# A change to a kernel

A Trainium2 kernel in raw Bass. Each change is traced through the code before it is run; then its result is given, and at the end why.

## The inputs

From the reference program:

~~~python
kernel_name = 'mk_seq_preln_d1_jaxref_r8_bb622b'
_drawn_inputs = setup_inputs
def setup_inputs(seed: int=0):
    np.random.seed(seed)
    _w = jnp.asarray
    def _L0_attn_setup():
        import jax, jax.numpy as jnp
        import numpy as np
        B, S, D, H = (4, 256, 128, 16)
        HD = D // H
        LN_EPS = 1e-05
        KERN_EPS = 1e-06
        def kernel_func(q, k):
            scores = jnp.einsum('bhqd,bhkd->bhqk', q, k) / jnp.sqrt(jnp.asarray(HD, q.dtype))
            w = jax.nn.relu(scores)
            return w / (jnp.sum(w, axis=-1, keepdims=True) + KERN_EPS)
        key = jax.random.key(seed)
        k1, k2, k3 = jax.random.split(key, 3)
        scale = 1.0 / np.sqrt(D)
        return {'x': jax.random.normal(k1, (B, S, D), dtype=jnp.float32), 'w_qkv': jax.random.normal(k2, (D, 3 * D), dtype=jnp.float32) * scale, 'w_out': jax.random.normal(k3, (D, D), dtype=jnp.float32) * scale, 'b_out': jnp.zeros((D,), dtype=jnp.float32), 'gamma': jnp.ones((D,), dtype=jnp.float32), 'beta': jnp.zeros((D,), dtype=jnp.float32)}
    _L0_attn_in = _L0_attn_setup()
    def _L0_ffn_setup():
        import jax, jax.numpy as jnp
        import numpy as np
        INPUT_SIZE = 128
        OUTPUT_SIZE = 128
        key = jax.random.key(seed)
        kx, kt, kp, ktn, kpn = jax.random.split(key, 5)
        x = jax.random.normal(kx, (8, 256, INPUT_SIZE), dtype=jnp.float32)
        theta = jax.random.normal(kt, (INPUT_SIZE, OUTPUT_SIZE), dtype=jnp.float32) * 0.02
        phi = jax.random.normal(kp, (INPUT_SIZE, OUTPUT_SIZE), dtype=jnp.float32) * 0.02
        theta_noise = jax.random.normal(ktn, (INPUT_SIZE, OUTPUT_SIZE), dtype=jnp.float32) * 0.01
        phi_noise = jax.random.normal(kpn, (INPUT_SIZE, OUTPUT_SIZE), dtype=jnp.float32) * 0.01
        return {'x': x, 'theta': theta, 'phi': phi, 'theta_noise': theta_noise, 'phi_noise': phi_noise}
    _L0_ffn_in = _L0_ffn_setup()
    _d = {'L0_attn_x': _L0_attn_in['x'], 'L0_attn_w_qkv': _L0_attn_in['w_qkv'], 'L0_attn_w_out': _L0_attn_in['w_out'], 'L0_attn_b_out': _L0_attn_in['b_out'], 'L0_attn_gamma': _L0_attn_in['gamma'], 'L0_attn_beta': _L0_attn_in['beta'], 'L0_ffn_theta': _L0_ffn_in['theta'], 'L0_ffn_phi': _L0_ffn_in['phi'], 'L0_ffn_theta_noise': _L0_ffn_in['theta_noise'], 'L0_ffn_phi_noise': _L0_ffn_in['phi_noise']}
    _x0 = _d['L0_attn_x']
    _d['L0_attn_x'] = jax.random.normal(jax.random.fold_in(jax.random.key(seed), 1), (1, 2048, 128), dtype=_x0.dtype)
    del _x0
    return _d
def setup_inputs(seed=0):
    import zlib
    import numpy as np
    out = dict(_drawn_inputs(seed))
    spreads = {'L0_attn_b_out': (0.0, 0.1), 'L0_attn_gamma': (1.0, 0.2), 'L0_attn_beta': (0.0, 0.1)}
    factors = {'L0_ffn_theta': 8.0, 'L0_ffn_theta_noise': 8.0}
    for name, (base, spread) in spreads.items():
        noise = np.random.default_rng([zlib.crc32(name.encode()), seed]).standard_normal(out[name].shape)
        drawn = base * np.exp(spread * noise) if base else spread * noise
        out[name] = jnp.asarray(drawn.astype(out[name].dtype))
    for name, factor in factors.items():
        out[name] = (out[name] * factor).astype(out[name].dtype)
    return out
~~~

## The kernel

This version passes the check below. Parts that the changes do not touch are left out, as marked.

~~~python
import math
from contextlib import ExitStack
import concourse.bass as bass
from concourse import mybir
F32 = mybir.dt.float32
F32R = mybir.dt.float32r
ALU = mybir.AluOpType
ACT = mybir.ActivationFunctionType
P = 128
S, D, H = 2048, 128, 16
HD = D // H
NT = S // P
TPC = 4
NC = NT // TPC
CW = TPC * P
G = 4
HPG = H // G
VW = 32
STEPS = G * NT
W_STEPS = 4
WARM_UP = 7
PSUM_PAIRS = 3
LAG = 2
FIRST_BOTH_LATE = ((4, 11, 13, 15), (3, 8, 10, 12, 14), (3, 5, 10, 12), (5, 8, 13))
DVE_BOTH_LATE = ((), (), (7,), (11,))
BOTH_LATE = ((3, 7, 11, 13, 15), (3, 5, 6, 8, 9, 11, 15), (3, 7, 11, 15), (3, 7, 11, 15))
LN_EPS = 1e-5
DEN_EPS = 1e-6 * math.sqrt(HD)
TWO_PI = 2 * math.pi
ROUND = 1.5 * 2.0**23
TWO_PI_PARTS = (6.28125, 0.0019340515136718750, TWO_PI - 6.28125 - 0.0019340515136718750)
PI_BELOW = 3.1415925
NORM_SEQ = 2
POST_SEQ = 7
class Own:
    def __init__(self, engine, sem, base=0):
        self.engine, self.sem, self.base, self.n = engine, sem, base, 0
    def later(self, instruction):
        self.n += 1
        instruction.then_inc(self.sem, 1)
    def wait(self):
        self.engine.wait_ge(self.sem, self.base + self.n)
    def __call__(self, instruction):
        self.later(instruction)
        self.wait()
def block_kernel(nc, x, w_qkv, w_out, b_out, gamma, beta, theta, phi, theta_noise, phi_noise, out):
# ... lines 47 to 49 left out
    with ctx:
        def sb(name, shape, dt=F32):
            return ctx.enter_context(nc.sbuf_tensor(name, shape, dt))
        def sem(name):
            return ctx.enter_context(nc.semaphore(name))
# ... lines 55 to 82 left out
        pv_dram = nc.dram_tensor("pv_dram", [G, HPG, VW, CW], F32).ap()
        inverse_dram = nc.dram_tensor("inverse_dram", [H, CW], F32).ap()
# ... lines 85 to 87 left out
        x1 = sb("x1", [P, TPC, D])
        x1T = sb("x1T", [P, CW])
        sq = sb("sq", [P, TPC, 2, D])
# ... lines 91 to 110 left out
        eps_dram = nc.dram_tensor("eps_dram", [NT, P], F32).ap()
        stats_p = sb("stats_p", [P, TPC, 6])
        mv_p = sb("mv_p", [P, TPC, 2])
        iv_p = sb("iv_p", [P, 2, TPC])
# ... lines 115 to 117 left out
        sc = [ctx.enter_context(nc.psum_tensor(f"sc{i}", [P, 2, CW], F32)) for i in range(PSUM_PAIRS)]
        pv = [ctx.enter_context(nc.psum_tensor(f"pv{i}", [P, CW], F32)) for i in range(2)]
# ... lines 120 to 183 left out
        scale_loaded = sem("scale_loaded")
        oT_three = sem("oT_three")
        o_zero = sem("o_zero")
        norm_own = sem("norm_own")
        normed = sem("normed")
        oT_done = sem("oT_done")
        oT_ready = sem("oT_ready")
        proj_done = sem("proj_done")
        y_ready = sem("y_ready")
        post_own = [sem("post_own0"), sem("post_own1")]
        iv_ready = [sem("iv_ready0"), sem("iv_ready1")]
        rs_ready = sem("rs_ready")
        x1_ready = sem("x1_ready")
        mean_back = sem("mean_back")
        x1T_done = sem("x1T_done")
        x1T_ready = sem("x1T_ready")
        ffn_done = sem("ffn_done")
        sq_ready = sem("sq_ready")
        sum_ready = sem("sum_ready")
        mag_ready = sem("mag_ready")
        x2_ready = sem("x2_ready")
        stored = sem("stored")
        means_own = sem("means_own")
        means_ready = sem("means_ready")
        wout_centred = sem("wout_centred")
        bias_centred = sem("bias_centred")
        x_tail_centred = sem("x_tail_centred")
        tail_ready = sem("tail_ready")
        scaled_done = sem("scaled_done")
        eps_ready = sem("eps_ready")
        tail_var = sem("tail_var")
        tail_std = sem("tail_std")
        tail_own = [sem("tail_own0"), sem("tail_own1")]
        def k_turn(c):
            return (4, 1, 2, 3)[c]
        def chunk(c):
            return bass.ds(c * TPC, TPC)
        class Part:
            def __init__(self, j, half=None):
                self.j, self.half = j, half
                self.n = j if half is None else j + half
                self.lo, self.tiles = (0, TPC) if half is None else (2 * half, 2)
                self.own = (post_own[half or 0], POST_SEQ * (0 if half else j))
                if half is None:
                    self.o_bank = self.y_bank = pv[1]
                    self.x1_bank = pv[0]
                else:
                    self.pv_bank, self.o_bank = sc[half][:, 0, :], sc[half][:, 1, :]
                    self.y_bank = sc[2][:, half, :]
                    self.x1_bank = self.pv_bank
            def sl(self):
                return slice(self.lo, self.lo + self.tiles)
            def cols(self):
                return slice(self.lo * P, (self.lo + self.tiles) * P)
            def all(self):
                return range(self.lo, self.lo + self.tiles)
            def rows(self):
                return bass.ds(self.j * TPC + self.lo, self.tiles)
            def pieces(self):
                if self.half is None:
                    return [(2 * self.j + i, range(2 * i, 2 * i + 2), pv[1]) for i in range(2)]
                return [(2 * (self.j + self.half) + i, range(self.lo + i, self.lo + i + 1), bank)
                        for i, bank in enumerate((self.o_bank, self.y_bank))]
        def pair_bank(c, s, late):
            return (2 * (STEPS * c + s) + late) % PSUM_PAIRS
        def act_takes_both(c, s):
            return s % NT in (BOTH_LATE if c else FIRST_BOTH_LATE)[s // NT]
        def dve_takes_both(c, s):
            return c == 0 and s % NT in DVE_BOTH_LATE[s // NT]
        def row(v, d):
            return v[:, :].unsqueeze(1).to_broadcast([P, d, D])
        with nc.Block() as block:
            @block.sync
            def _(sp):
                def replicate_q(c, g):
                    for j in range(4):
                        src = q_lo if j % 2 else q_hi
                        sp.dma_start(
                            q_rep[j:P:4, g, :].bitcast(F32),
                            src[32 * g:32 * g + 32, bass.ds(c * CW, CW)].bitcast(F32),
                        ).then_inc(q_loaded[g], 16)
                def replicate_k(g, lo, n, done, parts=range(4)):
                    for j in parts:
                        src = k_lo if j // 2 else k_hi
                        sp.dma_start(
                            k_rep[j:P:4, g, lo:lo + n].bitcast(F32),
                            src[32 * g:32 * g + 32, lo:lo + n].bitcast(F32),
                        ).then_inc(done, 16)
                def store(part):
                    sp.wait_ge(x2_ready, part.n + 1 if part.half is None else part.j + 2 * part.half + 2)
                    sp.dma_start(out_v[:, part.rows(), :], x2[:, part.sl(), :]).then_inc(stored, 16)
                def save_values(c, g):
                    m = G * c + g
                    sp.wait_ge(pv_out, m + 1)
                    if g == 0 and c > 0:
                        sp.wait_ge(raw_loaded, 16 * c)
                        sp.wait_ge(sums_loaded, 16 * c)
                    sp.dma_start(pv_dram[g].rearrange("i v q -> (i v) q"), pv_sb[:, :]).then_inc(pv_saved, 16)
# ... lines 282 to 296 left out
                def next_queries(c, g):
                    if c == 0:
                        sp.wait_ge(q_lo_ready, c + 2)
                    for s in scores:
                        sp.wait_ge(s, STEPS * c + NT * (g + 1))
                    replicate_q(c + 1, g)
                sp.dma_start(x_sb[:, 0:2, :], x_v[:, 0:2, :]).then_inc(x_loaded[0], 16)
# ... lines 304 to 345 left out
            def _(pool):
# ... lines 347 to 354 left out
                def pad_v(g):
                    heads = slice(HPG * g, HPG * (g + 1))
                    nc.gpsimd.memset(v_sb[:, :, heads, HD + 1:VW], 0.0).then_inc(v_pad, 1)
                pad_v(0)
                def means(c):
                    return mv[:, chunk(c), 0:1].to_broadcast([P, TPC, D])
                def normalise_x(c):
                    pool.wait_ge(rstd_ready, c + 1)
                    nc.gpsimd.tensor_tensor(xn[:, chunk(c), :], x_sb[:, chunk(c), :],
                                            means(c), ALU.subtract).then_inc(centred, 1)
                    pool.wait_ge(centred, c + 1)
                    nc.gpsimd.tensor_tensor(xn[:, chunk(c), :], xn[:, chunk(c), :],
                                            rstd[:, chunk(c)].unsqueeze(2).to_broadcast([P, TPC, D]),
                                            ALU.mult).then_inc(xn_ready, 1)
                pool.wait_ge(q_lo_ready, 1)
                pool.wait_ge(var_ready, NC)
                for g in range(1, G):
                    pad_v(g)
                pool.wait_ge(rstd_ready, NC)
                nc.gpsimd.tensor_tensor(eps_std[:, :], var_eps[:, :], rstd[:, :], ALU.mult).then_inc(std_ready, 1)
                pool.wait_ge(std_ready, 1)
                nc.gpsimd.tensor_scalar(eps_std[:, :], eps_std[:, :], DEN_EPS, None,
                                        ALU.mult).then_inc(eps_std_ready, 1)
                pool.wait_ge(eps_std_ready, 1)
                pool.wait_ge(angles_ready, 1)
# ... lines 380 to 394 left out
                def scale_o(c, groups):
                    rows = slice(0, HPG * HD * groups)
                    pool.wait_ge(raw_loaded, 16 * (c + 1))
                    pool.wait_ge(scale_loaded, 16 * (c + 1))
                    if c > 0:
                        pool.wait_ge(proj_done, c)
                    nc.gpsimd.tensor_tensor(oT[rows, :], o_raw[rows, :], o_scale[rows, :],
                                            ALU.mult).then_inc(oT_ready if groups == G else oT_three, 1)
                def mean_again(part):
                    pool.wait_ge(x1_ready, part.n + 1)
                    nc.gpsimd.tensor_tensor(x2[:, part.sl(), :], x1[:, part.sl(), :],
                                            mv[:, part.rows(), 0:1].to_broadcast([P, part.tiles, D]),
                                            ALU.add).then_inc(mean_back, 1)
                def finish(part):
                    mean_again(part)
                    for n, tiles, _ in part.pieces():
                        sl = slice(tiles.start, tiles.stop)
                        pool.wait_ge(sq_ready, n + 1)
                        nc.gpsimd.tensor_tensor(mag[:, sl, :], sq[:, sl, 0, :], sq[:, sl, 1, :],
                                                ALU.add).then_inc(sum_ready, 1)
                    pool.wait_ge(mag_ready, 2 * part.n + 2)
                    pool.wait_ge(mean_back, part.n + 1)
                    nc.gpsimd.tensor_tensor(x2[:, :, :], x2[:, :, :], mag[:, :, :], ALU.add).then_inc(x2_ready, 1)
                def centred_tail():
# ... lines 419 to 425 left out
                    nc.gpsimd.tensor_tensor(wout_tail[:, 1, :], wout_tail[:, 0, :], gamma_b[:, :],
                                            ALU.mult).then_inc(tail_ready, 1)
                    pool.wait_ge(bias_centred, 1)
                    nc.gpsimd.tensor_tensor(x_tail[:, 0, :, :], xn[:, last, :], row(bias_tail, TPC),
                                            ALU.add).then_inc(x_tail_centred, 1)
                    pool.wait_ge(x_tail_centred, 1)
                    nc.gpsimd.tensor_tensor(x_tail[:, 1, :, :], x_tail[:, 0, :, :], row(gamma_b, TPC),
                                            ALU.mult).then_inc(tail_ready, 1)
                nc.gpsimd.memset(eps_col[:, :], LN_EPS).then_inc(eps_ready, 1)
                scale_o(0, G)
                finish(Part(0))
# ... lines 437 to 448 left out
            def _(act):
                def root(c):
                    act.wait_ge(var_ready, c + 1)
                    nc.scalar.activation(rstd[:, chunk(c)], inv_var[:, chunk(c)], ACT.Sqrt).then_inc(rstd_ready, 1)
                def take_xT(c):
                    act.wait_ge(xT_done, c + 2)
                    nc.scalar.copy(xT[:, c * CW:(c + 1) * CW], xT_bank[c]).then_inc(xT_ready, 1)
                def take_k(c):
                    act.wait_ge(k_done, k_turn(c))
                    nc.scalar.copy(k_hi[:, c * CW:(c + 1) * CW], k_bank[c]).then_inc(k_hi_ready, 1)
                def take_q(c):
                    act.wait_ge(q_done, c + 1)
                    nc.scalar.copy(q_hi[:, c * CW:(c + 1) * CW], q_bank[c]).then_inc(q_hi_ready, 1)
                def take_v(c):
                    act.wait_ge(v_done, c + 1)
                    act.wait_ge(var_ready, c + 1)
                    nc.scalar.activation(v_sb[:, chunk(c), :, HD],
                                         inv_var[:, chunk(c)].unsqueeze(2).to_broadcast([P, TPC, H]), ACT.Sqrt)
                    for t in range(TPC):
                        n = c * TPC + t
                        last = nc.scalar.activation(v_sb[:, n, :, 0:HD],
                                                    v_bank[c][:, t * P:(t + 1) * P].rearrange("p (h d) -> p h d", h=H),
                                                    ACT.Copy, scale=inv_var[:, n:n + 1])
                    last.then_inc(v_ready, 1)
                def take_head(head, bank, n, ready, cols):
                    act.wait_ge(rep_done, n + 1)
                    nc.scalar.copy(head[:, cols], bank[:, cols]).then_inc(ready, 1)
                act.dma_start(x_sb[:, 2:TPC, :], x_v[:, 2:TPC, :]).then_inc(x_second, 16)
                act.wait_ge(ident_ready, 1)
                nc.scalar.activation(spare_act[:, :], ident[:, 0:1], ACT.Sqrt)
                for half in range(2):
                    act.wait_ge(xT_done, half + 1)
                    cols = slice(half * 2 * P, (half + 1) * 2 * P)
                    nc.scalar.copy(xT[:, cols], xT_bank[0][:, half, 0:2 * P]).then_inc(xT_ready, 1)
                take_xT(1)
                take_head(q_head, pv[0][:, :], 0, q_head_ready, slice(0, CW))
                take_head(k_head, sc[2][:, 1, :], 1, k_head_ready, slice(0, CW))
                take_v(0)
                def relu_step(c, s):
                    early, late = sc[pair_bank(c, s, 0)], sc[pair_bank(c, s, 1)]
                    act.wait_ge(scores[0], STEPS * c + s + 1)
                    none = dve_takes_both(c, s)
                    nc.scalar.activation(w_buf[:, s % W_STEPS, 0, :], early[:, 0, :],
                                         ACT.Relu).then_inc(relu[0], 2 if none else 1)
                    if none:
                        return
                    act.wait_ge(scores[1], STEPS * c + s + 1)
                    n = 2 if act_takes_both(c, s) else 1
                    nc.scalar.activation(w_buf[:, s % W_STEPS, 2:2 + n, :], late[:, 0:n, :],
                                         ACT.Relu).then_inc(relu[0], 1)
                def take_pv(m, bank):
                    act.wait_ge(pv_done, m + 1)
                    act.wait_ge(pv_saved, 16 * m)
                    nc.scalar.copy(pv_sb[:, :], bank[:, :]).then_inc(pv_out, 1)
                def trig():
                    act.wait_ge(angles_ready, 1)
                    nc.scalar.activation(ffn_w[:, :, :], angles[:, 0:2, :], ACT.Sin).then_inc(trig_done, 1)
                def sine_table():
                    nc.scalar.activation(spare_act[:, :], ident[:, 0:1], ACT.Sin)
                def sqrt_table():
                    nc.scalar.activation(spare_act[:, :], rstd[:, 0:1], ACT.Sqrt)
                def take_oT(part):
                    last = slice((G - 1) * HPG * HD, P)
                    act.wait_ge(oT_done, part.half + 1)
                    nc.scalar.copy(oT[last, part.cols()],
                                   part.o_bank[last, 0:part.tiles * P]).then_inc(oT_ready, 1)
                def post_root(part):
                    act.wait_ge(iv_ready[0], part.n + 1)
                    nc.scalar.activation(rs_p[:, part.sl()], iv_p[:, 0, part.sl()], ACT.Sqrt).then_inc(rs_ready, 1)
                def take_x1T(part):
                    act.wait_ge(x1T_done, part.n + 1)
                    nc.scalar.copy(x1T[:, part.cols()], part.x1_bank[:, 0:part.tiles * P]).then_inc(x1T_ready, 1)
                def square(part, i):
                    n, tiles, bank = part.pieces()[i]
                    act.wait_ge(ffn_done, n + 1)
                    nc.scalar.activation(sq[:, tiles.start:tiles.stop, :, :].rearrange("p t c d -> p (t c d)"),
                                         bank[:, 0:len(tiles) * 2 * D], ACT.Square).then_inc(sq_ready, 1)
                def magnitude(part, i):
                    n, tiles, _ = part.pieces()[i]
                    if i == 0:
                        act.wait_ge(iv_ready[1], part.n + 1)
                    act.wait_ge(sum_ready, n + 1)
                    for t in tiles:
                        last = nc.scalar.activation(mag[:, t, :], mag[:, t, :], ACT.Sqrt, scale=iv_p[:, 1, t:t + 1])
                    last.then_inc(mag_ready, 1)
                def after_pass(j):
                    part = Part(j)
                    return [((1, 4), lambda: post_root(part)), ((1, 13), lambda: take_x1T(part)),
                            ((2, 5), lambda: square(part, 0)), ((2, 9), lambda: square(part, 1)),
                            ((2, 13), lambda: magnitude(part, 0)), ((3, 5), lambda: magnitude(part, 1))]
                def run_pass(c, hooks):
                    for g in range(G):
                        for k in range(NT):
                            relu_step(c, NT * g + k)
                            if k == 1 and not c == g == 0:
                                take_pv(G * c + g - 1, pv[(g + 1) % 2])
                            for at, hook in hooks:
                                if at == (g, k):
                                    hook()
                run_pass(0, [((0, 0), lambda: take_k(1)), ((0, 1), lambda: take_xT(2)),
                             ((0, 2), lambda: take_v(1)), ((0, 3), lambda: take_k(2)), ((0, 4), lambda: take_xT(3)),
                             ((0, 5), lambda: take_k(3)), ((0, 6), lambda: take_k(0)), ((0, 7), lambda: take_q(0)),
                             ((0, 8), lambda: take_v(2)), ((0, 10), lambda: take_v(3)),
                             ((0, 12), lambda: root(0)), ((0, 12), lambda: root(1)),
                             ((0, 13), lambda: root(2)), ((0, 13), lambda: root(3)),
                             ((1, 8), lambda: take_q(1)), ((2, 8), lambda: take_q(2)),
                             ((3, 8), lambda: take_q(3)), ((2, 7), sine_table), ((2, 14), trig), ((3, 11), sqrt_table)])
                for c in range(1, NC):
                    run_pass(c, after_pass(c - 1))
                halves = [Part(NC - 1, 0), Part(NC - 1, 1)]
                act.wait_ge(pv_done, G * NC)
                act.wait_ge(pv_saved, 16 * (G * NC - 1))
                for part in halves:
                    nc.scalar.copy(pv_sb[:, part.cols()], pv[1][:, part.cols()]).then_inc(pv_out, 1)
                def tail_root(part):
                    act.wait_ge(tail_var, part.half + 1)
                    nc.scalar.activation(std_p[:, part.sl()], mv_p[:, part.sl(), 1], ACT.Sqrt,
                                         bias=eps_col[:, :]).then_inc(tail_std, 1)
                act.wait_ge(eps_ready, 1)
                for stage in (take_oT, tail_root, take_x1T):
                    for part in halves:
                        stage(part)
                for stage in (square, magnitude):
                    for part in halves:
                        stage(part, 0)
                        stage(part, 1)
            @block.vector
            def _(dve):
                own = Own(dve, ln_own)
                rows = Own(dve, rows_own)
                nc.vector.memset(averager[:, :], 1 / D).then_inc(averager_ready, 1)
                dve.wait_ge(ident_ready, 1)
                nc.vector.tensor_reduce(low_rows[:, 0:1], ident[:, :].rearrange("p (a j) -> p a j", j=2)[:, :, 1],
                                        mybir.AxisListType.X, ALU.add)
                rows(nc.vector.tensor_reduce(low_rows[:, 1:2], ident[:, :].rearrange("p (a j) -> p a j", j=4)[:, :, 2:4],
                                             mybir.AxisListType.XY, ALU.add))
                rows(nc.vector.tensor_scalar_mul(low_rows[:, :], low_rows[:, :], -1.0))
                def statistics(c):
                    dve.wait_ge(x_loaded[c], 16)
                    for t in range(c * TPC, (c + 1) * TPC):
                        if t == 2:
                            dve.wait_ge(x_second, 16)
                        last = nc.vector.bn_stats(stats[:, t, :], x_sb[:, t, :])
                    last.then_inc(stats_own, 1)
                def variance(c):
                    dve.wait_ge(stats_own, c + 1)
                    for t in range(c * TPC, (c + 1) * TPC):
                        last = nc.vector.bn_aggr(mv[:, t, :], stats[:, t, :])
                    own(last)
                    own(nc.vector.tensor_scalar_add(var_eps[:, chunk(c)], mv[:, chunk(c), 1], LN_EPS))
                    nc.vector.reciprocal(inv_var[:, chunk(c)], var_eps[:, chunk(c)]).then_inc(var_ready, 1)
                def low_part(lo, hi, hi_ready, lo_ready, c, bank, turn):
                    cols = slice(c * CW, (c + 1) * CW)
                    dve.wait_ge(hi_ready, turn)
                    nc.vector.tensor_tensor(lo[:, cols], bank, hi[:, cols].bitcast(F32),
                                            ALU.subtract).then_inc(lo_ready, 1)
                def take_k(c):
                    low_part(k_lo, k_hi, k_hi_ready, k_lo_ready, c, k_bank[c], k_turn(c))
                def take_q(c):
                    low_part(q_lo, q_hi, q_hi_ready, q_lo_ready, c, q_bank[c], c + 1)
                def low_rows_of(out, head, bank, n, ready, cols):
                    dve.wait_ge(ready, 1)
                    nc.vector.scalar_tensor_tensor(out=out[:, cols], in0=head[:, cols].bitcast(F32),
                                                   scalar=low_rows[:, n:n + 1], in1=bank[:, cols], op0=ALU.mult, op1=ALU.add).then_inc(rep_ready, 1)
                def take_weights():
                    centred_w = sc[2][:, 1, 0:3 * D].rearrange("p (h c d) -> p c h d", h=H, c=3)
                    dve.wait_ge(w_centred, 1)
                    for n in range(2):
                        nc.vector.tensor_copy(w_rep[:, n, :].rearrange("p (h d j) -> p h d j", h=HPG, j=4),
                                              centred_w[:, n, 0:HPG].unsqueeze(3).to_broadcast([P, HPG, HD, 4])
                                              ).then_inc(w_rep_ready, 1)
                    nc.vector.tensor_copy(w3[:, :, :].rearrange("p c (h d) -> p c h d", h=H),
                                          centred_w).then_inc(w3_ready, 1)
# ... lines 622 to 627 left out
                low_rows_of(k_rep[:, 0, 0:CW], k_head, sc[2][:, 1, :], 1, k_head_ready, slice(P, CW))
                def relu_step(c, s):
                    early, late = sc[pair_bank(c, s, 0)], sc[pair_bank(c, s, 1)]
                    both = act_takes_both(c, s)
                    dve.wait_ge(scores[0], STEPS * c + s + 1)
                    nc.vector.tensor_scalar(w_buf[:, s % W_STEPS, 1, :], early[:, 1, :],
                                            0.0, None, ALU.max).then_inc(relu[1], 2 if both else 1)
                    if not both:
                        dve.wait_ge(scores[1], STEPS * c + s + 1)
                        n = 0 if dve_takes_both(c, s) else 1
                        nc.vector.tensor_scalar(w_buf[:, s % W_STEPS, 2 + n:4, :], late[:, n:2, :],
                                                0.0, None, ALU.max).then_inc(relu[1], 1)
                def normalise(half, bank, tiles):
                    own = Own(dve, norm_own, NORM_SEQ * half)
                    n = tiles.stop - tiles.start
# ... lines 643 to 650 left out
                    nc.vector.tensor_tensor(
                        o_sb[:, tiles, (G - 1) * HPG * HD:].rearrange("p t (i d) -> p t i d", i=HPG),
                        pvT[:, :, :, 0:HD], den[:, tiles, :].unsqueeze(3).to_broadcast([P, n, HPG, HD]),
                        ALU.mult).then_inc(normed, 1)
                def invert_sums(c, groups):
                    rows = slice(0, HPG * HD * groups)
                    own = Own(dve, inverse_own, c)
                    dve.wait_ge(sums_loaded, 16 * (c + 1))
                    if c > 0:
                        dve.wait_ge(inverse_saved, 16 * c)
                    dve.wait_ge(eps_loaded, 16 * NC)
                    own(nc.vector.tensor_tensor(sums[rows, :], sums[rows, :], eps_spread[rows, c, :], ALU.add))
                    nc.vector.reciprocal(inverse[rows, :], sums[rows, :]).then_inc(inverse_ready, 1)
                def trig_angles(own):
                    both = angles[:, 0:2, :]
                    def add_noise():
                        dve.wait_ge(angles_loaded, 64)
                        own(nc.vector.tensor_tensor(both, both, angles[:, 2:4, :], ALU.add))
                    def in_turns():
                        nc.vector.tensor_scalar(turns[:, 0, :], angles[:, 0, :], 1 / TWO_PI, 0.25, ALU.mult, ALU.add)
                        own(nc.vector.tensor_scalar(turns[:, 1, :], angles[:, 1, :], 1 / TWO_PI, None, ALU.mult))
                    def whole_turns():
                        own(nc.vector.tensor_scalar_add(turns[:, :, :], turns[:, :, :], ROUND))
                        own(nc.vector.tensor_scalar_add(turns[:, :, :], turns[:, :, :], -ROUND))
                    def subtract(part):
                        own(nc.vector.scalar_tensor_tensor(out=both, in0=turns[:, :, :], scalar=-part, in1=both,
                                                           op0=ALU.mult, op1=ALU.add))
                    def clamp():
                        own(nc.vector.tensor_scalar_add(angles[:, 0, :], angles[:, 0, :], math.pi / 2))
                        nc.vector.tensor_scalar(both, both, PI_BELOW, -PI_BELOW, ALU.min,
                                                ALU.max).then_inc(angles_ready, 1)
                    return [add_noise, in_turns, whole_turns,
                            *(lambda part=part: subtract(part) for part in TWO_PI_PARTS), clamp]
                def residual(part):
                    if part.j == 0:
                        dve.wait_ge(consts_loaded, 64)
                        dve.wait_ge(xb_ready, 2 * NC - 1)
                    dve.wait_ge(proj_done, part.n + 1)
                    nc.vector.tensor_tensor(
                        y[:, part.sl(), :],
                        part.y_bank[:, 0:part.tiles * P].rearrange("p (t d) -> p t d", t=part.tiles),
                        xn[:, part.rows(), :], ALU.add).then_inc(y_ready, 1)
                    dve.wait_ge(y_ready, part.n + 1)
                def post_stats(part, src):
                    for t in part.all():
                        last = nc.vector.bn_stats(stats_p[:, t, :], src[:, t, :])
                    part.chain(last)
                def post_inverse(part, norm):
                    nc.vector.memset(spare[:, :], 0.0)
                    for t in part.all():
                        last = nc.vector.bn_aggr(mv_p[:, t, :], stats_p[:, t, :])
                    part.chain(last)
                    part.chain(nc.vector.tensor_scalar_add(iv_p[:, norm, part.sl()], mv_p[:, part.sl(), 1], LN_EPS))
                    nc.vector.reciprocal(iv_p[:, norm, part.sl()],
                                         iv_p[:, norm, part.sl()]).then_inc(iv_ready[norm], 1)
                def times_gamma(part, piece):
                    for t in part.all()[2 * piece:2 * piece + 2]:
                        last = nc.vector.scalar_tensor_tensor(out=y[:, t, :], in0=y[:, t, :], scalar=mv_p[:, t, 0:1],
                                                              in1=gamma_b[:, :], op0=ALU.subtract, op1=ALU.mult)
                    if piece == 1:
                        part.chain.later(last)
                def first_residual(part, piece):
                    dve.wait_ge(rs_ready, part.n + 1)
                    part.chain.wait()
                    for t in part.all()[2 * piece:2 * piece + 2]:
                        last = nc.vector.scalar_tensor_tensor(
                            out=x1[:, t, :], in0=y[:, t, :], scalar=rs_p[:, t:t + 1],
                            in1=x_sb[:, bass.ds(part.j * TPC + t, 1), :].rearrange("p o d -> p (o d)"),
                            op0=ALU.mult, op1=ALU.add)
                    if piece == 1:
                        last.then_inc(x1_ready, 1)
                        dve.wait_ge(x1_ready, part.n + 1)
                def centre_ffn_w():
                    dve.wait_ge(means_done, 1)
                    nc.vector.tensor_copy(eps_T[:, :], pv[0][0:NT, 2 * D:2 * D + P]).then_inc(eps_T_ready, 1)
                    both = ffn_w[:, :, :].rearrange("p c d -> p (c d)")
                    nc.vector.tensor_tensor(both, both, pv[0][:, 0:2 * D], ALU.subtract).then_inc(ffn_w_ready, 1)
                def start_chain(part):
                    part.chain = Own(dve, *part.own)
                    return part
                def after_pass(j):
                    part = start_chain(Part(j))
                    return [((0, 7), lambda: invert_sums(j, G)),
                            ((0, 13), lambda: residual(part)), ((0, 15), lambda: post_stats(part, y)),
                            ((1, 3), lambda: post_inverse(part, 0)), ((1, 5), lambda: times_gamma(part, 0)),
                            ((1, 6), lambda: times_gamma(part, 1)), ((1, 8), lambda: first_residual(part, 0)),
                            ((1, 9), lambda: first_residual(part, 1)), ((1, 11), lambda: post_stats(part, x1)),
                            ((1, 15), lambda: post_inverse(part, 1)),
                            ((3, 15), lambda: dve.wait_ge(x2_ready, part.n + 1))]
                def run_pass(c, hooks):
                    for g in range(G):
                        for k in range(NT):
                            relu_step(c, NT * g + k)
                            for at, hook in hooks:
                                if at == (g, k):
                                    hook()
# ... lines 747 to 756 left out
                def tail_means():
                    own = Own(dve, means_own)
                    nc.vector.tensor_reduce(row_means[:, 0:1], wout_sb[:, :], mybir.AxisListType.X, ALU.add)
                    own(nc.vector.tensor_reduce(row_means[:, 1:2], bout_b[:, :], mybir.AxisListType.X, ALU.add))
                    nc.vector.tensor_scalar_mul(row_means[:, :], row_means[:, :], 1 / D).then_inc(means_ready, 1)
# ... lines 762 to 766 left out
                def tail_stats(part):
                    dve.wait_ge(proj_done, part.n + 1)
                    for n, t in enumerate(part.all()):
                        last = nc.vector.bn_stats(stats_p[:, t, :], part.y_bank[:, n * P:(n + 1) * P])
                    own[part.half](last)
                def tail_variance(part):
                    for t in part.all():
                        last = nc.vector.bn_aggr(mv_p[:, t, :], stats_p[:, t, :])
                    last.then_inc(tail_var, 1)
                def tail_inverse(part):
                    dve.wait_ge(tail_std, part.half + 1)
                    own[part.half].later(nc.vector.reciprocal(rs_p[:, part.sl()], std_p[:, part.sl()]))
                def tail_x1(part):
                    dve.wait_ge(scaled_done, part.half + 1)
                    own[part.half].wait()
                    for n, t in enumerate(part.all()):
                        last = nc.vector.scalar_tensor_tensor(
                            out=x1[:, t, :], in0=pv[part.half][:, n * P:(n + 1) * P], scalar=rs_p[:, t:t + 1],
                            in1=x_sb[:, bass.ds(part.j * TPC + t, 1), :].rearrange("p o d -> p (o d)"),
                            op0=ALU.mult, op1=ALU.add)
                    last.then_inc(x1_ready, 1)
                    dve.wait_ge(x1_ready, part.n + 1)
                def tail_sum(part, i):
                    n, (t,), _ = part.pieces()[i]
                    dve.wait_ge(sq_ready, n + 1)
                    nc.vector.tensor_tensor(mag[:, t, :], sq[:, t, 0, :], sq[:, t, 1, :],
                                            ALU.add).then_inc(sum_ready, 1)
                def tail_finish(part, i):
                    n, (t,), _ = part.pieces()[i]
                    if i == 0:
                        dve.wait_ge(mean_back, part.n + 1)
                    dve.wait_ge(mag_ready, n + 1)
                    nc.vector.tensor_tensor(x2[:, t, :], x2[:, t, :], mag[:, t, :], ALU.add).then_inc(x2_ready, 1)
                for part in halves:
                    normalise(part.half, part.pv_bank, part.sl())
                first, second = halves
                tail_stats(first)
                tail_variance(first)
                tail_stats(second)
                tail_inverse(first)
                tail_variance(second)
                tail_x1(first)
                tail_inverse(second)
                tail_x1(second)
                for stage in (lambda p: post_stats(p, x1), lambda p: post_inverse(p, 1)):
                    for part in halves:
                        stage(part)
                dve.wait_ge(x2_ready, NC - 1)
                for stage in (tail_sum, tail_finish):
                    for part in halves:
                        stage(part, 0)
                        stage(part, 1)
            @block.tensor
            def _(pe):
                def transpose_first():
                    for t in range(TPC):
                        if t % 2 == 0:
                            pe.wait_ge(x_second if t else x_loaded[0], 16)
                        last = nc.tensor.transpose(xT_bank[0][:, t // 2, t % 2 * P:(t % 2 + 1) * P], x_sb[:, t, :], ident[:, :])
                        if t % 2:
                            last.then_inc(xT_done, 1)
                def project_rep(n, bank):
                    pe.wait_ge(w_rep_ready, n + 1)
                    nc.tensor.matmul(bank, w_rep[:, n, :], xT[:, 0:CW], start=True,
                                     stop=True).then_inc(rep_done, 1)
                def transpose_x(c):
                    pe.wait_ge(x_loaded[c], 16)
                    if c == 2:
                        pe.wait_ge(xT_ready, 3)
                    elif c == 3:
                        pe.wait_ge(k_hi_ready, k_turn(2))
                        pe.wait_ge(k_lo_ready, k_turn(2))
                    for t in range(TPC):
                        last = nc.tensor.transpose(xT_bank[c][:, t * P:(t + 1) * P], x_sb[:, c * TPC + t, :],
                                                   ident[:, :])
                    last.then_inc(xT_done, 1)
                def project_k(c):
                    pe.wait_ge(xT_ready, c + 2)
                    if c == 2:
                        pe.wait_ge(v_ready, 2)
                    elif c == 0:
                        pe.wait_ge(k_hi_ready, k_turn(3))
                        pe.wait_ge(k_lo_ready, k_turn(3))
                    nc.tensor.matmul(k_bank[c], w3[:, 1, :], xT[:, c * CW:(c + 1) * CW], start=True,
                                     stop=True).then_inc(k_done, 1)
                def project_q(c):
                    if c > 0:
                        pe.wait_ge(pv_out, c)
                    else:
                        pe.wait_ge(k_hi_ready, NC)
                        pe.wait_ge(k_lo_ready, NC)
                    nc.tensor.matmul(q_bank[c], w3[:, 0, :], xT[:, c * CW:(c + 1) * CW], start=True,
                                     stop=True).then_inc(q_done, 1)
                def project_v(c):
# ... lines 861 to 871 left out
                    last.then_inc(v_done, 1)
                def warm_up(n, bank):
                    for _ in range(n):
                        nc.tensor.matmul(bank[:, 0:P], ident[:, :], ident[:, :], start=True, stop=True)
# ... lines 876 to 889 left out
                def score_step(c, s):
                    g, k = divmod(s, NT)
                    first = c == 0
                    if k == 0:
                        if first and g == 0:
                            pe.wait_ge(rep_ready, 2)
                        else:
                            pe.wait_ge(q_loaded[g], 64 * (c + 1) - (64 if g == 0 else 0))
                    if first and g == 0 and k == 1:
                        pe.wait_ge(rep_ready, 3)
# ... lines 900 to 919 left out
                def value_step(c, s):
# ... lines 921 to 925 left out
                    if k == 0:
# ... lines 927 to 940 left out
                        if not first and g == 3:
                            pe.wait_ge(sq_ready, 2 * c)
                    if first and g == 0 and k == 0:
                        pe.wait_ge(k_hi_ready, k_turn(1))
# ... lines 945 to 950 left out
                    if k == NT - 1:
                        last.then_inc(pv_done, 1)
                def transpose_tiles(bank, src, tiles, done):
                    for n, t in enumerate(tiles):
                        last = nc.tensor.transpose(bank[:, n * P:(n + 1) * P], src(t), ident[:, :])
                    last.then_inc(done, 1)
                def transpose_pv(half, bank, tiles):
                    pe.wait_ge(pv_out, G * NC + half)
                    transpose_tiles(bank, lambda t: pv_sb[:, t * P:(t + 1) * P], tiles, pvT_done)
                def transpose_o(part):
                    pe.wait_ge(o_zero, 1)
                    pe.wait_ge(normed, part.half + 1)
                    transpose_tiles(part.o_bank, lambda t: o_sb[:, t, :], part.all(), oT_done)
                def project_out(part):
                    pe.wait_ge(oT_ready, part.n + 1)
                    if part.half is None:
                        pe.wait_ge(pv_out, G * (part.j + 1))
                    else:
                        pe.wait_ge(oT_three, 1)
                    for n, t in enumerate(part.all()):
                        last = nc.tensor.matmul(part.y_bank[:, n * P:(n + 1) * P], oT[:, t * P:(t + 1) * P],
                                                wout_sb[:, :], start=True, stop=True)
                    last.then_inc(proj_done, 1)
                def transpose_x1(part):
                    pe.wait_ge(x1_ready, part.n + 1)
                    if part.half is None:
                        pe.wait_ge(pv_out, G * part.j + G + 1)
                    transpose_tiles(part.x1_bank, lambda t: x1[:, t, :], part.all(), x1T_done)
                def ffn_means():
                    pe.wait_ge(averager_ready, 1)
                    pe.wait_ge(trig_done, 1)
                    pe.wait_ge(q_hi_ready, NC)
                    pe.wait_ge(q_lo_ready, NC)
                    nc.tensor.matmul(pv[0][:, 0:2 * D], averager[:, :], ffn_w[:, :, :].rearrange("p c d -> p (c d)"),
                                     start=True, stop=True)
                    pe.wait_ge(eps_std_ready, 1)
                    nc.tensor.transpose(pv[0][0:NT, 2 * D:2 * D + P], eps_std[:, :],
                                        ident[:, :]).then_inc(means_done, 1)
                def ffn(part, i):
                    n, tiles, bank = part.pieces()[i]
                    if i == 0:
                        pe.wait_ge(x1T_ready, part.n + 1)
                        if part.half is None:
                            pe.wait_ge(pv_out, G * part.j + G + 2)
                    elif part.half is None:
                        pe.wait_ge(sq_ready, n)
                    for m, t in enumerate(tiles):
                        last = nc.tensor.matmul(bank[:, m * 2 * D:(m + 1) * 2 * D], x1T[:, t * P:(t + 1) * P],
                                                ffn_w[:, :, :].rearrange("p c d -> p (c d)"), start=True, stop=True)
                    last.then_inc(ffn_done, 1)
                def after_pass(j):
                    part = Part(j)
                    return [((0, 12), lambda: project_out(part)),
                            ((1, 11), lambda: transpose_x1(part)), ((2, 4), lambda: ffn(part, 0)),
                            ((2, 8), lambda: ffn(part, 1))]
                def run_pass(c, hooks):
                    for s in range(STEPS):
                        score_step(c, s)
                        if s < LAG and c > 0:
                            value_step(c - 1, STEPS - LAG + s)
                        if s == 0:
                            if c == 0:
                                project_k(1)
                            continue
                        g, k = divmod(s - 1, NT)
                        for at, hook in hooks:
                            if at == (g, k):
                                hook()
                        if s >= LAG:
                            value_step(c, s - LAG)
# ... lines 1021 to 1034 left out
                def tail_x(part, which, bank):
                    nc.tensor.matmul(bank[:, 0:part.tiles * P], ident[:, :],
                                     x_tail[:, which, part.sl(), :].rearrange("p t d -> p (t d)"),
                                     start=True, stop=False)
                def project_tail(part, which, bank, done):
                    if which == 0:
                        pe.wait_ge(oT_ready, part.n + 1)
                        pe.wait_ge(oT_three, 1)
                    for n, t in enumerate(part.all()):
                        last = nc.tensor.matmul(bank[:, n * P:(n + 1) * P], oT[:, t * P:(t + 1) * P],
                                                wout_tail[:, which, :], start=False, stop=n == part.tiles - 1)
                    last.then_inc(done, 1)
# ... lines 1047 to 1064 left out
_INS = ["x", "w_qkv", "w_out", "b_out", "gamma", "beta", "theta", "phi", "theta_noise", "phi_noise"]
def kernel(**inputs):
# ... lines 1067 to 1071 left out
    for name in _INS:
# ... lines 1073 to 1075 left out
        args.append(nc.dram_tensor(f"{name}_dram", a.shape, mybir.dt.from_np(a.dtype), kind="ExternalInput").ap())
    args.append(nc.dram_tensor("out_dram", (1, S, D), F32, kind="ExternalOutput").ap())
# ... lines 1078 to 1081 left out
~~~

## The check

Each version is built for the chip and then run in the instruction-level simulator with its race detector on. The run must end, and the outputs must be finite and agree with the reference within bounds. A version can fail by a data race, a semaphore race, a deadlock, NaN or inf, wrong values, a read of memory that it has not written, or a refusal by the build. The simulator fills memory that was never written with NaN and refuses most reads of bytes that still belong to an earlier tile.

## Change 1, to the kernel above

~~~diff
--- before.py
+++ after.py
@@ -484,7 +484,7 @@
                 take_head(q_head, pv[0][:, :], 0, q_head_ready, slice(0, CW))
                 take_head(k_head, sc[2][:, 1, :], 1, k_head_ready, slice(0, CW))
                 take_v(0)
-                def relu_step(c, s):
+                def relu_step(c, s, between=None):
                     early, late = sc[pair_bank(c, s, 0)], sc[pair_bank(c, s, 1)]
                     act.wait_ge(scores[0], STEPS * c + s + 1)
                     none = dve_takes_both(c, s)
@@ -492,6 +492,8 @@
                                          ACT.Relu).then_inc(relu[0], 2 if none else 1)
                     if none:
                         return
+                    if between is not None:
+                        between()
                     act.wait_ge(scores[1], STEPS * c + s + 1)
                     n = 2 if act_takes_both(c, s) else 1
                     nc.scalar.activation(w_buf[:, s % W_STEPS, 2:2 + n, :], late[:, 0:n, :],
@@ -539,7 +541,7 @@
                 def run_pass(c, hooks):
                     for g in range(G):
                         for k in range(NT):
-                            relu_step(c, NT * g + k)
+                            relu_step(c, NT * g + k, (lambda: take_q(2)) if c == 0 and (g, k) == (2, 8) else None)
                             if k == 1 and not c == g == 0:
                                 take_pv(G * c + g - 1, pv[(g + 1) % 2])
                             for at, hook in hooks:
@@ -551,8 +553,7 @@
                              ((0, 8), lambda: take_v(2)), ((0, 10), lambda: take_v(3)),
                              ((0, 12), lambda: root(0)), ((0, 12), lambda: root(1)),
                              ((0, 13), lambda: root(2)), ((0, 13), lambda: root(3)),
-                             ((1, 8), lambda: take_q(1)), ((2, 8), lambda: take_q(2)),
-                             ((3, 8), lambda: take_q(3)), ((2, 7), sine_table), ((2, 14), trig), ((3, 11), sqrt_table)])
+                             ((1, 8), lambda: take_q(1)), ((3, 8), lambda: take_q(3)), ((2, 7), sine_table), ((2, 14), trig), ((3, 11), sqrt_table)])
                 for c in range(1, NC):
                     run_pass(c, after_pass(c - 1))
                 halves = [Part(NC - 1, 0), Part(NC - 1, 1)]
@@ -568,10 +569,14 @@
                 for stage in (take_oT, tail_root, take_x1T):
                     for part in halves:
                         stage(part)
-                for stage in (square, magnitude):
-                    for part in halves:
-                        stage(part, 0)
-                        stage(part, 1)
+                first, second = halves
+                square(first, 0)
+                square(first, 1)
+                magnitude(first, 0)
+                magnitude(first, 1)
+                square(second, 1)
+                magnitude(second, 0)
+                magnitude(second, 1)
             @block.vector
             def _(dve):
                 own = Own(dve, ln_own)
@@ -786,6 +791,20 @@
                             op0=ALU.mult, op1=ALU.add)
                     last.then_inc(x1_ready, 1)
                     dve.wait_ge(x1_ready, part.n + 1)
+                def x1_inverses():
+                    for t in range(TPC):
+                        last = nc.vector.bn_stats(stats_p[:, t, :], x1[:, t, :])
+                    own[1](last)
+                    for t in range(TPC):
+                        last = nc.vector.bn_aggr(mv_p[:, t, :], stats_p[:, t, :])
+                    own[1](last)
+                    own[1](nc.vector.tensor_scalar_add(iv_p[:, 1, :], mv_p[:, :, 1], LN_EPS))
+                    nc.vector.reciprocal(iv_p[:, 1, :], iv_p[:, 1, :]).then_inc(iv_ready[1], 2)
+                def tail_square(part, i):
+                    n, (t,), bank = part.pieces()[i]
+                    dve.wait_ge(ffn_done, n + 1)
+                    nc.vector.tensor_tensor(sq[:, t, :, :].rearrange("p c d -> p (c d)"), bank[:, 0:2 * D],
+                                            bank[:, 0:2 * D], ALU.mult).then_inc(sq_ready, 1)
                 def tail_sum(part, i):
                     n, (t,), _ = part.pieces()[i]
                     dve.wait_ge(sq_ready, n + 1)
@@ -808,14 +827,17 @@
                 tail_x1(first)
                 tail_inverse(second)
                 tail_x1(second)
-                for stage in (lambda p: post_stats(p, x1), lambda p: post_inverse(p, 1)):
-                    for part in halves:
-                        stage(part)
+                x1_inverses()
                 dve.wait_ge(x2_ready, NC - 1)
-                for stage in (tail_sum, tail_finish):
-                    for part in halves:
-                        stage(part, 0)
-                        stage(part, 1)
+                tail_sum(first, 0)
+                tail_sum(first, 1)
+                tail_square(second, 0)
+                tail_sum(second, 0)
+                tail_finish(first, 0)
+                tail_sum(second, 1)
+                tail_finish(first, 1)
+                tail_finish(second, 0)
+                tail_finish(second, 1)
             @block.tensor
             def _(pe):
                 def transpose_first():
~~~

### Trace

1. Hunks in order.
   a. ACT `relu_step` gains `between=None`, called after the early relu and before `act.wait_ge(scores[1], ...)`.
   b. ACT `run_pass` passes `take_q(2)` as `between` at c=0, (2,8); touches q_hi, `q_done`, `q_hi_ready`.
   c. The hook `((2, 8), lambda: take_q(2))` goes.
   d. ACT tail: square(first,0), square(first,1), two magnitudes of first, square(second,1), two magnitudes of second. square(second,0) goes.
   e. DVE gains `x1_inverses` (stats_p, mv_p, iv_p, `own[1]`, `iv_ready[1]` by 2) and `tail_square` (reads a PSUM bank twice, writes sq, increments `sq_ready`).
   f. DVE tail: post_stats/post_inverse of the halves go, `x1_inverses()` comes, and sums, square and finishes are reordered.

2. Hunks a–c: can the earlier `take_q(2)` lock up? Step s = 2*16+8 = 40. `DVE_BOTH_LATE[2]` is (7,), so `none` is false and `between` runs once. It waits `q_done` >= 3, from `project_q(2)`, whose hook position is not printed (score_step and value_step are also partly left out). Pair banks are (2s+late)%3: late(40) = 81%3 = 0, early(41) = 1, late(41) = 2, early(42) = 0, late(42) = 85%3 = 1. Previously take_q(2) ran after relu 40 and before relu 41, and late(42) needs bank 1, which early(41) holds. So the PE hook must already have followed score_step(41) or an earlier one. score_step(41) needs banks 1 and 2, last used by late(39) and early(40), whose relus, on ACT and DVE, do not wait for `take_q(2)`. value_step(38), ahead of it on PE, needs only step 38. `project_q(2)` also needs `pv_out` >= 2, given by take_pv(1) at ACT step (2,1). No cycle appears.

3. Does the move disturb a count? `q_hi_ready` has take_q(0), (1), (2), (3) in that order still, at (0,7), (1,8), (2,8), (3,8). `relu[0]` gets its early increment before `between` and its late one after. The DVE low part waits `q_hi_ready` >= 3 as before.

4. `x1_inverses`, buffers. It reads all of x1: tail_x1(first) waits `x1_ready` >= 4 and tail_x1(second) waits >= 5, so both halves have landed. It overwrites stats_p, whose readers were tail_variance(first) and (second). Those end in `tail_var`, ACT's tail_root waits on that, and `tail_inverse` waits `tail_std` 1 and 2, so the reads and ACT's read of `mv_p[:, :, 1]` are over. Each internal dependency goes through `own[1](...)`, an increment followed by a wait. `own` is built in unprinted lines, but tail_stats already uses it as a pair of Own objects.

5. `iv_ready[1]`, counts. Parts 0..2 give 3. The reciprocal adds 2, giving 5. magnitude(first) waits part.n+1 = 4 and magnitude(second) waits 5: one increment meets both, with all four columns written. The old reader of iv_p[:,1,:], ACT's magnitude for part 2, precedes `x2_ready` = 3, on which DVE waits at (3,15) of the last pass. The removed post_inverse memsets only `spare`, and its chain on `post_own` loses no outside consumer in the printed lines.

6. `tail_square`, operand legality. `nc.vector.tensor_tensor(sq..., bank[:, 0:2 * D], bank[:, 0:2 * D], ALU.mult)` has both tensor inputs in PSUM. For second, piece 0 has bank `o_bank` = sc[1][:, 1, :]. The Trainium skill's PSUM page states that a VectorE instruction may take at most one tensor input from PSUM, and that the second of two is read as zeros with no error reported. On silicon the square would then be 0 and the magnitudes of tile 2 wrong. That page describes a silent case rather than a refusal, and the skill does not say whether the builder checks it or the simulator models it. This remains a fault that may show as a refusal or as wrong values.

7. `sq_ready`, counts by hand. Parts 0..2 give two each: 6. Pieces of the halves number 2*(3+half)+i: 6, 7 for first; 8, 9 for second. ACT raises it for first to 7 and 8. DVE's tail_sum(first,0) waits 7 and tail_sum(first,1) waits 8, both met by ACT alone, provided no other increment can come sooner. DVE's own tail_square comes after those waits in its queue, and ACT's square(second,1) comes after both of its own earlier ones, so 7 and 8 are unambiguous.

8. `sq_ready`, values 9 and 10. Two increments remain: DVE's `tail_square(second, 0)` and ACT's `square(second, 1)`. Next on DVE is `tail_sum(second, 0)`, which waits n+1 = 9. What orders ACT's increment against DVE's?
   - ACT reaches square(second,1) after magnitude(first,1), which waits `sum_ready` >= 8. That comes from tail_sum(first,1), issued before tail_square. It says nothing of tail_square's completion.
   - square(second,1) then waits `ffn_done` >= 10, while tail_square waits `ffn_done` >= 9. Both are PE increments.
   - PE's `ffn` waits on `sq_ready` only in `elif part.half is None`, so for halves no edge runs from tail_square to ffn(second,1).
   Nothing makes ACT's increment follow DVE's.

9. A concrete order: tail_sum(first,1) completes, ACT runs both magnitudes of first, and `ffn_done` is already 10. ACT squares tile 3 and raises `sq_ready` to 9 while tail_square is still in flight. DVE's wait for 9 passes, and tail_sum reads `sq[:, 2, 0, :]` and `sq[:, 2, 1, :]` behind an unfinished write. The Vector page warns that the DVE drain does not make a same-engine read-after-write safe, so queue order does not close this. In the other order DVE's increment meets the 9. One wait can thus be met by either of two engines' increments. That is a semaphore race on the dependency graph whatever the timing; the read of sq that follows is the accompanying data hazard.

10. Remaining places. `tail_sum(second, 1)` waits 10, which needs both increments. `sum_ready` is raised in order first0, first1, second0, second1 by DVE, after Pool's six are behind the `x2_ready` >= 3 wait; magnitude waits 7, 8, 9, 10. `mag_ready` is ACT only. tail_finish(first,0) now stands between tail_sum(second,0) and (second,1): it waits `mag_ready` 7 and `mean_back` 4, which ACT and Pool reach without second's sums. ACT's square(second,1) needs no DVE step after that, so no cycle. `x2_ready` is raised four times by DVE in the old order: the stores wait 5 and 7, met after first's pair and second's pair.

11. PSUM neighbours: ACT's square(second,1) reads `y_bank` = sc[2][:, 1, :], and DVE's tail_square reads sc[1][:, 1, :]. With CW = 512 fp32 each half of a pair is one 2 KiB bank, so the two engines are in separate banks.

12. Weighing: the ambiguous wait for 9 on `sq_ready` follows wholly from printed lines and lies on every schedule's graph. The double PSUM operand is a second fault, whose showing at build is uncertain. A refusal would come sooner if the builder makes that check, but the stated behaviour is silence. The forecast is a semaphore race on `sq_ready` in the tail.

Verdict before the run: it fails with a semaphore race (chance of passing: 6 in 100).

### Result

The version was refused by the build.

~~~text
AssertionError: tensor_tensor: in0 and in1 cannot both be in PSUM; an instruction reads at most one non-scalar input from PSUM (copy one to SBUF first)
  line 1100, in kernel: block_kernel(nc, *args)
  line 580, in block_kernel: @block.vector
  line 834, in _: tail_square(second, 0)
  line 806, in tail_square: nc.vector.tensor_tensor(sq[:, t, :, :].rearrange("p c d -> p (c d)"), bank[:, 0:2 * D],
~~~

## Trying a fix

Step 6 found it: `tail_square(second, 0)` passes `bank` as both tensor inputs, the refused `in0` and `in1`. One input must be staged in SBUF, and `sq` is free there. Steps 8 and 9's `sq_ready` race remains, so second's sums must wait for 10.

~~~diff
--- before.py
+++ after.py
@@ -804,9 +804,10 @@
                     n, (t,), bank = part.pieces()[i]
                     dve.wait_ge(ffn_done, n + 1)
-                    nc.vector.tensor_tensor(sq[:, t, :, :].rearrange("p c d -> p (c d)"), bank[:, 0:2 * D],
-                                            bank[:, 0:2 * D], ALU.mult).then_inc(sq_ready, 1)
+                    both = sq[:, t, :, :].rearrange("p c d -> p (c d)")
+                    own[part.half](nc.vector.tensor_copy(both, bank[:, 0:2 * D]))
+                    nc.vector.tensor_tensor(both, both, bank[:, 0:2 * D], ALU.mult).then_inc(sq_ready, 1)
                 def tail_sum(part, i):
                     n, (t,), _ = part.pieces()[i]
-                    dve.wait_ge(sq_ready, n + 1)
+                    dve.wait_ge(sq_ready, 2 * part.n + 2 if part.half else n + 1)
                     nc.vector.tensor_tensor(mag[:, t, :], sq[:, t, 0, :], sq[:, t, 1, :],
                                             ALU.add).then_inc(sum_ready, 1)
~~~

The multiply now has one PSUM input, and `own[1]` orders it after the copy. The waits for 7 and 8 stay with ACT; the wait for 10 counts both remaining increments. ACT's `square(second, 1)` needs `sum_ready` 8, already issued, and PE's `ffn_done` 10, so no printed cycle appears. The old `sq` readers end before `x2_ready` 3. The left-out construction of `own` and PE tail carry the remaining risk, which seems small. Chance of passing: 88 in 100.

The patched version passed the check.

The run confirms that the staged square builds and that the tail passes with it; the patched version was not run on a chip. The operand fault is cured. The wait for 10 orders more than needed: tile 2's sum now waits for ACT's square of tile 3, an overlap given up. "second's sums must wait for 10" is too strong, since a separate semaphore for DVE's square would serve. No run tested that wait alone.

## Why change 1 failed

The rule is one tensor input from PSUM per VectorE instruction; the build enforces it, and the Trainium skill's PSUM page has the same limit. Before the change, ACT's `square` read the bank as the single input of an `activation`.

A second fault stood behind the refusal and was not run by itself. An increment that a wait did not count is safe if it is ordered after the wait, or after the increments that the wait counted. For the wait for 9, the printed lines give neither order between ACT's and DVE's increments; PE's tail, which issues the `ffn` calls of the halves, is left out. Before the change, ACT alone raised `sq_ready` from 6 to 10 in the tail, in queue order. In the patched version the wait for 10 counts both.

On a chip. The build refuses this version, so no program exists and nothing reaches a chip.

The trace in hindsight. Step 6 found the deciding operands and the right limit, and left a refusal open. The false step is step 12: with "the stated behaviour is silence" it took an account of what the hardware does as evidence about the builder, and ranked the semaphore race first. Its claim that the race "follows wholly from printed lines" is also too strong, since the lines of PE's tail that issue the `ffn` calls of the halves are left out.

The choice was open in the printed material: the operands break a stated instruction limit on every schedule, and an operand refusal comes before any semaphore is raised. `sc` made by `nc.psum_tensor` and the twice-named `bank` sufficed to see the broken limit.

Steps 8 and 9 hold as reasoning about a second fault, which no run showed: the build stopped first, and the patched version had already closed it. The counts 7, 8, 9 and 10 recount correctly.

To carry over. When a VectorE instruction takes two tensor inputs, check where each input lives: the same PSUM slice given twice still counts as two PSUM inputs. Rank such a broken operand limit ahead of races, which need a built program.
